# A change to a kernel

A Trainium2 kernel in raw Bass. Each change is traced through the code before it is run; then its result is given, and at the end why.

## The inputs

From the reference program:

~~~python
kernel_name = 'mk_flamingo_gated_d2_seqx_r8_5d1c3a'
~~~

The reference program's inputs, by name, type and shape:

~~~text
x: float32 [64, 64, 256]
ctx_2048: float32 [64, 64, 256]
g_xattn: float32 [2]
g_ffn: float32 [2]
L0_xattn_Wq: float32 [256, 256]
L0_xattn_bq: float32 [256]
L0_xattn_Wk: float32 [256, 256]
L0_xattn_bk: float32 [256]
L0_xattn_Wv: float32 [256, 256]
L0_xattn_bv: float32 [256]
L0_xattn_Wo: float32 [256, 256]
L0_xattn_bo: float32 [256]
L0_ffn_gate_w: float32 [16, 256]
L0_ffn_gate_b: float32 [16]
L0_ffn_w1: float32 [16, 176, 256]
L0_ffn_b1: float32 [16, 176]
L0_ffn_w2: float32 [16, 256, 176]
L0_ffn_b2: float32 [16, 256]
L0_ffn_w3: float32 [16, 176, 256]
L0_ffn_b3: float32 [16, 176]
L0_ffn_ws1: float32 [352, 256]
L0_ffn_bs1: float32 [352]
L0_ffn_ws2: float32 [256, 352]
L0_ffn_bs2: float32 [256]
L0_ffn_ws3: float32 [352, 256]
L0_ffn_bs3: float32 [352]
L1_xattn_w: float32 [256]
L1_xattn_u: float32 [256]
L1_ffn_gate_weight: float32 [64, 256]
L1_ffn_gate_up_weights: float32 [64, 256, 192]
L1_ffn_down_weights: float32 [64, 96, 256]
~~~

## The kernel

This version passes the check below. Parts that the changes do not touch are left out, as marked.

~~~python
from contextlib import ExitStack
import concourse.bass as bass
from concourse import mybir
F32 = mybir.dt.float32
BF16 = mybir.dt.bfloat16
I32 = mybir.dt.int32
U32 = mybir.dt.uint32
ALU = mybir.AluOpType
ACT = mybir.ActivationFunctionType
AX = mybir.AxisListType.X
P = 128
D = 256
# ... lines 13 to 31 left out
TD = 16
YB = 8
HB = 4
NB = TD // HB
# ... lines 36 to 39 left out
RS = NB
SUM_ROOM = 8
NB_OF = {"a": NB, "b": NB - 1}
ROUND = 12582912.0
VT = YB
# ... lines 45 to 53 left out
L0 = Layer("a", 16, 6, 176, 2, True)
L1 = Layer("b", 64, 8, 96, 1, False)
MT = max(L0.tiles, L1.tiles)
def flamingo(nc, x, ctxT, gates, wqkvT, bqkv, woT, bo, gate0T, gate0b, exp0, exp0b, sh1T, sh3T, sh2T, shb, bs2,
# ... lines 58 to 65 left out
    with ctx:
# ... lines 67 to 72 left out
        def sem(name):
            return ctx.enter_context(nc.semaphore(name))
# ... lines 75 to 82 left out
        before = sb("before", [P, P], BF16)
# ... lines 84 to 96 left out
        h_y = sb("h_y", [P, YB, D])
        e_xT = h_y[:].rearrange("p (s c a) d -> p s c (a d)", s=2, c=KC)
        ps = ctx.enter_context(nc.psum_tensor("ps", [P, 8, 512], F32))
# ... lines 100 to 138 left out
        with ExitStack() as st:
            s_ = sb_in(st)
            s_("h_x", [P, NB, HB, RW])
# ... lines 142 to 158 left out
        with ExitStack() as st:
            s_ = sb_in(st)
            s_("h_x", [P, NB, HB, RW])
# ... lines 162 to 164 left out
        with ExitStack() as st:
            s_ = sb_in(st)
            h_x = s_("h_x", [P, NB, HB, RW])
            h_ix = s_("h_ix", [P, NB * HB], I32)
            h_oh = s_("h_oh", [P, HB, CH1])
            h_mw = s_("h_mw", [P, HB, 2, CH1])
            h_sum = s_("h_sum", [P, NB, HB, 2])
# ... lines 172 to 181 left out
                w1_base = nc.sbuf_base
                w_all1 = s1("w_all1", [P, L1.E * L1.W])
                in_front = (nc.sbuf_top - big - w1_base) // (L1.W * 4)
            h_gu = s_("h_gu", [P, 2, 2 * L0.H])
            w_bias = s_("w_bias", [P, L0.E * 2 * L0.H])
            h_c = s_("h_c", [P, 2, L0.K * D])
            if nc.sbuf_base < g0_end:
                s_("gap", [P, (g0_end - nc.sbuf_base) // 4])
            w_all0 = s_("w_all0", [P, L0.E * L0.W])
            assert nc.sbuf_base <= nc.sbuf_top - big, (nc.sbuf_base, nc.sbuf_top - big)
        with ExitStack() as st:
            s_ = sb_in(st)
            s_("h_x", [P, NB, HB, RW])
            s_("routing", [P, (g1_end - nc.sbuf_base) // 4])
            w_n1 = s_("w_n1", [P, GT, D])
            w_wu = s_("w_wu", [P, 2 * KC])
            w_dec = s_("w_dec", [P, KC, GB, SEQ + 1])
            w_k = s_("w_k", [P, KC, GB, SEQ + 1])
            w_v = s_("w_v", [P, 2, KC, GS])
            w_o = s_("w_o", [P, KC, GB, SEQ + 1])
            minus = s_("minus", [P, P])
            w_a2 = s_("w_a2", [P, KC, GB, SEQ + 1])
            w_e2 = s_("w_e2", [P, KC, GB, SEQ + 1])
            w_ex = s_("w_ex", [P, KC, 2, GB, SEQ])
            w_ev = s_("w_ev", [P, GB, SEQ + 1])
            w_max = s_("w_max", [P, KC, GB, SEQ])
            w_p = s_("w_p", [P, KC, GB, SEQ + 1])
            w_q = s_("w_q", [P, KC, GB, SEQ + 1])
            w_n = s_("w_n", [P, KC, GB, SEQ])
            w_d = s_("w_d", [P, KC, GB, SEQ])
            w_m = s_("w_m", [P, GB, SEQ])
            w_y = s_("w_y", [P, KC, GB, SEQ])
            w_end = nc.sbuf_base
            k_a = s_("k_a", [P, GT, L0.K * D])
            assert nc.sbuf_base <= nc.sbuf_top - big, (nc.sbuf_base, nc.sbuf_top - big)
        with ExitStack() as st:
            s_ = sb_in(st)
            s_("h_x", [P, NB, HB, RW])
            c_a = s_("c_a", [P, GT, CHOICES * D])
            c_x = s_("c_x", [P, GT, D])
            assert nc.sbuf_base <= nc.sbuf_top - big
# ... lines 223 to 229 stand in the diff
        const_ready = sem("const_ready")
        tanh_done = sem("tanh_done")
        var_ready = sem("var_ready")
        std_ready = sem("std_ready")
        xn_ready = sem("xn_ready")
        tr_done = sem("tr_done")
        xT_ready = sem("xT_ready")
        ctx_in = [sem(f"ctx_in{s}") for s in range(2)]
        kv_done = sem("kv_done")
        kv_out = sem("kv_out")
        kv_st = [sem(f"kv_st{s}") for s in range(2)]
        q_done = sem("q_done")
        q_out = sem("q_out")
        q_st = sem("q_st")
        pad_zero = sem("pad_zero")
        kq_in = [sem(f"kq_in{s}") for s in range(2)]
        v_in = sem("v_in")
        sc_done = sem("sc_done")
        sub_done = sem("sub_done")
        exp_done = sem("exp_done")
        pt_done = sem("pt_done")
        pt_ready = sem("pt_ready")
        pv_done = sem("pv_done")
        o_done = sem("o_done")
        ot_done = sem("ot_done")
        ot_ready = sem("ot_ready")
        o_st = [sem(f"o_st{s}") for s in range(2)]
        o_in = [sem(f"o_in{s}") for s in range(2)]
        op_done = sem("op_done")
        d_in = sem("d_in")
        bo_in = sem("bo_in")
        gate_in = sem("gate_in")
        shared_in = sem("shared_in")
        void0_st = [sem(f"void0_st{s}") for s in range(2)]
        diag_zero = sem("diag_zero")
        front_free = sem("front_free")
        g_var = sem("g_var")
        g_std = sem("g_std")
        g_norm = sem("g_norm")
        g_tr = sem("g_tr")
        g_xT = sem("g_xT")
        g_logit = sem("g_logit")
        g_less = sem("g_less")
        g_exp = sem("g_exp")
        g_hot = sem("g_hot")
        g_rank = sem("g_rank")
        g_slot = sem("g_slot")
        tiles_done = sem("tiles_done")
        tiles_sum = sem("tiles_sum")
        sh_done = sem("sh_done")
        sh_silu = sem("sh_silu")
        sh_h = sem("sh_h")
        sh_z = sem("sh_z")
        sh_zu = sem("sh_zu")
        lay = {}
        for L in (L0, L1):
            n = L.name
            lay[n] = dict(
                row_st=[sem(f"row_st{n}{s}") for s in range(RS)],
                x_in=[sem(f"x_in{n}{s}") for s in range(NB_OF[n])],
                ix_ready=sem(f"ix_ready{n}"),
                t_done=sem(f"t_done{n}"),
                t_ready=sem(f"t_ready{n}"),
                u_done=sem(f"u_done{n}"),
                b_done=sem(f"b_done{n}"),
                s_done=sem(f"s_done{n}"),
                h_done=sem(f"h_done{n}"),
                ht_done=sem(f"ht_done{n}"),
                ht_ready=sem(f"ht_ready{n}"),
                d_done=sem(f"d_done{n}"),
# ... lines 300 to 305 stand in the diff
        c_in = [sem(f"c_in{j}") for j in range(GT)]
        c_done = sem("c_done")
        wk_y = sem("wk_y")
        wk_t = sem("wk_t")
        wk_less = sem("wk_less")
        wk_exp = sem("wk_exp")
        wk_scale = sem("wk_scale")
        g_scale = sem("g_scale")
        t_in = [sem(f"t_in{s}") for s in range(2)]
        t_done = sem("t_done")
        wk_yt = sem("wk_yt")
        wk_yu = sem("wk_yu")
        wk_v = [sem(f"wk_v{s}") for s in range(2)]
        wk_vu = sem("wk_vu")
        wk_in = sem("wk_in")
        wk_var = sem("wk_var")
        wk_std = sem("wk_std")
        wk_xn = sem("wk_xn")
        wk_tr = sem("wk_tr")
        wk_k = sem("wk_k")
        k_in = sem("k_in")
        k_done = sem("k_done")
        w_in = sem("w_in")
        x_st = sem("x_st")
        out_st = sem("out_st")
        void_in = sem("void_in")
        void1_st = sem("void1_st")
        block = ctx.enter_context(nc.Block())
        stages = ["A", "B", "G0", "H0", "M", "H1", "I1"]
        turn_bank = {"a": 2, "b": 4}
        logit_bank = {"a": 2, "b": 7}
        rank_bank = {"a": 3, "b": 7}
        spread = (2, 3, 6)
        done = {"a": 0, "b": NG}
        def tiles_of_groups(L, n):
            return NTOK // NG * L.K // P * n + L.E - 1
        SUM_PARTS = {"a": 6, "b": 5}
        sum_at = {"a": {}, "b": {}}
        place_a = {}
        room = {}
        j = 0
        for t in range(NT - GT):
# ... lines 348 to 359 left out
        halves = [h_x[:, NB - 1].rearrange("p j c -> p (j c)")[:, 0:CHOICES // 2 * D], s_b[:]]
# ... lines 361 to 378 left out
        def rows_landed(eng, L):
            for s in range(NB):
                eng.wait_ge(lay[L.name]["row_st"][s], 16 * GT * L.K * (NG // NB))
        def results_landed(eng, L):
            for s in range(YB):
                eng.wait_ge(lay[L.name]["y_st"][s], 16 * (L.tiles // YB))
        @block.sync
        def _(sp):
# ... lines 387 to 499 left out
            def token_in(t):
                if t % GT == 0:
                    n = tiles_of_groups(L1, t // GT + 1)
                    for s in range(YB):
                        sp.wait_ge(lay["b"]["y_st"][s], 16 * ((n - s + YB - 1) // YB))
# ... lines 505 to 516 left out
            def slots(L):
                q = lay[L.name]
# ... lines 519 to 521 left out
                if L is L1:
                    for t, step in sum_at["b"].items():
                        load_at.setdefault((step - SUM_ROOM + 3) // HB + nb - 1, []).append(t)
                n = L.tiles // HB
                for m in range(max(n, max(load_at, default=0) + 1)):
                    if m < n:
                        if m >= nb:
                            sp.wait_ge(q["t_done"], HB * (m - nb + 1) + 2)
                            sp.wait_ge(q["ix_ready"], m - nb + 1)
                        sp.dma_start(h_x[:, m % nb], rows[:, m * HB:(m + 1) * HB, :]).then_inc(q["x_in"][m % nb], 16)
                    if L is L0 and nb <= m < nb + L1.tiles // VT:
# ... lines 533 to 586 left out
        def _(pool):
# ... lines 588 to 606 left out
                    pool.memset(place[L.name][:, k:k + 1], float(1 << L.bits * k))
            count(tail[:, :, 1:CH1], [[P * CHOICES, NT], [1, CHOICES]], step=CHOICES)
            pool.drain().then_inc(const_ready, 4)
            pool.memset(k_diag[1][:], 0.0)
            pool.memset(v_diag[:], 0.0)
            pool.dma_start(void_d.rearrange("(n p) c -> p n c", p=P), voids).then_inc(void_in, 16)
            pool.wait_ge(void_in, 16)
            pool.memset(k_diag[0][:], 0.0)
            pool.drain().then_inc(diag_zero, 1)
            def default_copy(i):
                pool.dma_start(default_rows[i], default_tiles).then_inc(void_in, 16)
                pool.wait_ge(void_in, 16 * i + 32)
            for i in range(VOID_A):
                default_copy(i)
            end_stage(pool, "A")
            pool.wait_ge(tanh_done, 1)
            pool.wait_ge(bo_in, 16)
            pool.tensor_tensor(bo_row[:], bo_row[:], tgate[:, 0:1].to_broadcast([P, D]), ALU.mult)
            pool.drain()
            for t in range(0, NT, GT):
                pool.tensor_tensor(x_res[:, t:t + GT, :], x_res[:, t:t + GT, :],
                                   bo_row[:].unsqueeze(1).to_broadcast([P, GT, D]), ALU.add)
            for i in range(VOID_B):
                pool.wait_ge(sc_done, i + 1)
                default_copy(VOID_A + i)
            def numbers(L):
                count(r_l[L.name]["ie"][:], [[1, L.E]])
                pool.drain().then_inc(const_ready, 1)
            def dispatch(L):
                q = lay[L.name]
                for g in range(NG):
                    pool.wait_ge(g_slot, done[L.name] + g + 1)
                    if L is L0 and g >= 2:
                        voids_landed(pool, g)
                    for j in range(GT):
                        for k in range(L.K):
                            pool.indirect_dma_start(
                                xs_d[L.name], bass.IndirectOffsetOnAxis(ap=slot_of[:, g * GT + j, k:k + 1], axis=0),
                                h_x[:, g % NB, j, :], None).then_inc(q["row_st"][g % NB], 16)
            def experts(L):
                q = lay[L.name]
# ... lines 648 to 655 stand in the diff
                for b in range(0, L.tiles // TD):
                    body(b)
            pool.wait_ge(sc_done, NG)
            numbers(L0)
            end_stage(pool, "B")
            dispatch(L0)
            experts(L0)
            wait_stage(pool, "H0")
            dispatch(L1)
            experts(L1)
            results_landed(pool, L1)
            wait_stage(pool, "I1")
        @block.tensor
        def _(pe):
            for L in (L0, L1):
                for name in ("t_done", "u_done", "ht_done", "d_done"):
                    pe.sem_inc(lay[L.name][name], 2)
            def transposes(g):
                pe.wait_ge(xn_ready, g + 1)
                if g:
                    pe.wait_ge(xT_ready, g)
                for j in range(GT):
                    for c in range(KC):
                        m = pe.transpose(ps[:, c, j * P:(j + 1) * P], n_x[:, g % 2, j, c * P:(c + 1) * P], ident[:])
                m.then_inc(tr_done, 1)
            def projection(j, src):
                for c in range(KC):
                    m = pe.matmul(ps[:, 2 + j, :], a_w[:, (j // KC) * KC + c, (j % KC) * P:(j % KC) * P + P],
                                  src[:, c, :], start=(c == 0), stop=(c == KC - 1))
                return m
            def keys_and_values(g):
                pe.wait_ge(ctx_in[g % 2], 16 * (g // 2) + 16)
                for j in range(2 * KC):
                    if g:
                        pe.wait_ge(kv_out, 2 * KC * (g - 1) + j + 1)
                    projection(j, a_ctx[:, g % 2]).then_inc(kv_done, 1)
            def queries(g):
                pe.wait_ge(xT_ready, g + 1)
                for j in range(KC):
                    if g:
                        pe.wait_ge(q_out, KC * (g - 1) + j + 1)
# ... lines 697 to 716 left out
            def scores_of(g, s, b, used=True):
                pe.wait_ge(kq_in[s], 16 * 2 * TB * b + 16 * 2 * TB)
                if used:
# ... lines 720 to 770 left out
            def turned(L, g):
                pe.wait_ge(g_norm, done[L.name] + g + 1)
                for j in range(GT):
                    for c in range(KC):
                        m = pe.transpose(ps[:, turn_bank[L.name] + c, j * P:(j + 1) * P], h_x[:, g % NB, j, c * P:(c + 1) * P],
# ... lines 776 to 795 left out
            def experts_of_tiles(L, nth):
                pe.wait_ge(tiles_done, nth)
# ... lines 798 to 833 left out
            logits(L0, 1, e_g0)
            projected(2)
            ranks(L0, 1)
            pe.wait_ge(shared_in, 16 * 5)
            for g in range(NG):
                for q in range(3):
                    shared_up(g, q)
                if g + 2 < NG:
                    turned(L0, g + 2)
                if g + 3 < NG:
                    projected(g + 3)
                if g + 2 < NG:
                    logits(L0, g + 2, e_g0)
                if g and g + 1 < NG:
                    ranks(L0, g + 1)
                shared_down(g)
            experts_of_tiles(L0, 1)
            end_stage(pe, "G0")
            def experts(L, w_all):
                q = lay[L.name]
                h1 = L.H // L.NC
                def tr(i, s, b):
                    nb = NB_OF[L.name]
                    if s % HB == 0:
                        pe.wait_ge(q["x_in"][i // HB % nb], 16 * (i // HB // nb) + 16)
                    for c in range(KC):
                        m = pe.transpose(ps[:, s % 2, c * P:(c + 1) * P],
                                         h_x[:, i // HB % nb, s % HB, c * P:(c + 1) * P], ident[:])
                    m.then_inc(q["t_done"], 1)
                def up(i, s, e):
                    pe.wait_ge(q["t_ready"], i + 3)
                    for c in range(KC):
                        m = pe.matmul(ps[:, 2 + s % 2, 0:2 * L.H], h_xT[:, s % 2, c, :],
                                      w_all[:, bass.ds(e * L.W + c * 2 * L.H, 2 * L.H)],
                                      start=(c == 0), stop=(c == KC - 1))
                    m.then_inc(q["u_done"], 1)
                def turn(i, s):
                    pe.wait_ge(q["h_done"], i + 3)
                    for j in range(L.NC):
                        m = pe.transpose(ps[0:h1, 4 + s % 2, j * P:(j + 1) * P],
                                         h_h[:, s % 2, j * h1:(j + 1) * h1], ident[:])
# ... lines 875 to 881 stand in the diff
                                      w_all[0:w, bass.ds(e * L.W + L.up0 + j * D, D)],
                                      start=(j == 0), stop=(j == L.NC - 1))
                    m.then_inc(q["d_done"], 1)
                last = [None] * 4
                def body(b, first):
                    known = list(last)
                    for s in range(TD):
                        j = TD * b + s
                        tr(j, s, b)
                        if not (first and s < 1):
                            up(j - 1, (s - 1) % TD, known[s + 3])
                        if s % 4 == 0:
                            known += four_experts(pe, L, TD // 4 * b + s // 4)
                        if not (first and s < 2):
                            turn(j - 2, (s - 2) % TD)
                        if not (first and s < 3):
                            down(j - 3, (s - 3) % TD, known[s + 1])
                    last[:] = known[TD:]
                pe.wait_ge(w_in, 16 * w_count[L.name])
                body(0, True)
                for b in range(1, L.tiles // TD):
                    body(b, False)
                n = L.tiles
                known = last
                up(n - 1, (n - 1) % TD, known[3])
                turn(n - 2, (n - 2) % TD)
                down(n - 3, (n - 3) % TD, known[1])
                turn(n - 1, (n - 1) % TD)
                down(n - 2, (n - 2) % TD, known[2])
                down(n - 1, (n - 1) % TD, known[3])
            experts(L0, w_all0)
            end_stage(pe, "H0")
            def last_choices_summed():
                pe.wait_ge(k_in, 16)
                pe.wait_ge(wk_yu, 2)
                for h in range(2):
                    for k in range(L0.K):
                        m = pe.matmul(ps[:, h, :], ident[:], k_a[:, 2 * h:2 * h + 2, k * D:(k + 1) * D],
                                      start=(k == 0), stop=(k == L0.K - 1))
                m.then_inc(k_done, 1)
            def differences(g, c):
# ... lines 923 to 969 left out
        def _(act):
            act.sem_inc(ot_ready, 1)
            for s in range(2):
                act.sem_inc(o_st[s], 16)
            for L in (L0, L1):
                act.sem_inc(lay[L.name]["t_ready"], 2)
                act.sem_inc(lay[L.name]["ht_ready"], 2)
            act.sem_inc(lay["a"]["y_done"], YB)
# ... lines 978 to 1056 left out
                r_p = r_l[L.name]["p"]
                act.wait_ge(g_less, done[L.name] + g + 1)
                act.activation(r_p[:], r_p[:], ACT.Exp).then_inc(g_exp, 1)
            def shared_gate(g, q):
                n = 3 * g + q
                w = HSP[q]
                act.wait_ge(sh_done, n + 1)
                act.wait_ge(sh_h, n + 1)
                act.activation(e_sg[0:w, n % 2, :], ps[0:w, 4 + 2 * (n % 2), :], ACT.Silu, bias=e_b[0:w, q:q + 1])\
                   .then_inc(sh_silu, 1)
            results_out(NG - 2, 0, NG // 2 - 1)
            deviations(L0, 0)
            turned(L0, 0)
            results_out(NG - 1, 1, NG // 2 - 1)
            exponentials_of(L0, 0)
            end_stage(act, "B")
            def voids_in(g):
                if g >= 4:
                    voids_landed(act, g - 2)
                for i in range(voids_of(g), voids_of(g + 1)):
                    act.dma_start(default_rows[i], default_tiles).then_inc(void0_st[g % 2], 16)
            voids_in(2)
            deviations(L0, 1)
            turned(L0, 1)
            exponentials_of(L0, 1)
            voids_in(3)
            deviations(L0, 2)
            for g in range(NG):
                if g + 4 < NG:
                    voids_in(g + 4)
                for q in range(3):
                    shared_gate(g, q)
                if g + 2 < NG:
                    turned(L0, g + 2)
                if g + 3 < NG:
                    deviations(L0, g + 3)
                if g + 2 < NG:
                    exponentials_of(L0, g + 2)
            end_stage(act, "G0")
            def experts(L):
                q = lay[L.name]
# ... lines 1098 to 1104 stand in the diff
                    if L.bias:
# ... lines 1106 to 1117 stand in the diff
                    if t % GT == 0:
                        n = tiles_of_groups(L0, t // GT + 1)
                        for s in range(YB):
                            act.wait_ge(lay["a"]["y_st"][s], 16 * ((n - s + YB - 1) // YB))
                    if t >= 2:
                        act.wait_ge(t_done, t - 1)
                    act.dma_start(h_c[:, t % 2], y_tok[t // GT, :, t % GT, 0:L0.K * D]).then_inc(t_in[t % 2], 16)
                y_tok = y_d["a"][0:NTOK * CHOICES].rearrange("(g j p k) d -> g p j (k d)", j=GT, p=P, k=CHOICES)
                first_tokens = {step: t for t, step in sum_at["a"].items()} if L is L0 else {}
                def result(i):
                    s = i % TD
                    if i >= YB:
                        act.wait_ge(q["y_st"][s % YB], 16 * (i // YB))
# ... lines 1131 to 1142 stand in the diff
                        if not (first and s < 2):
                            turn(j - 2, (s - 2) % TD)
                        if j in first_tokens:
                            token_in(first_tokens[j])
                act.preload_act_table(ACT.Silu)
                for b in range(L.tiles // TD):
# ... lines 1149 to 1161 stand in the diff
                act.wait_ge(wk_var, n)
                act.activation(rstd[:, part], mean_v[:, part], ACT.Sqrt).then_inc(wk_std, 1)
            def scaled(g, dst):
                for j in range(GT):
                    t = g * GT + j
                    m = act.activation(dst[:, j, 0:D], x_res[:, t, :], ACT.Identity, bias=mean[:, t:t + 1],
                                       scale=rstd[:, t:t + 1])
                return m
            def keys_normalised(g):
                act.wait_ge(wk_scale, 2 if g == NG - 1 else 1)
                if g:
                    act.wait_ge(wk_tr, g)
                scaled(g, w_n1).then_inc(wk_xn, 1)
            def rows_normalised(g):
                act.wait_ge(g_scale, g + 1)
                scaled(g, h_x[:, g % NB]).then_inc(g_norm, 1)
            def keys_turned(g):
                act.wait_ge(wk_tr, g + 1)
                for c in range(KC):
                    m = act.copy(w_k[:, c, :, 1:SEQ + 1], ps[:, 4 + c, :].rearrange("p (b t) -> p b t", t=SEQ))
                m.then_inc(wk_k, 1)
            def decays(g, c):
                outs = (w_a2[:, c, :, 1:SEQ + 1], w_e2[:, c, :, 1:SEQ + 1], w_ex[:, c, 0], w_ex[:, c, 1])
                shifts = (w_wu[:, c:c + 1], None, None, w_wu[:, KC + c:KC + c + 1])
                for v in range(4):
                    n = 4 * (2 * g + c) + v
                    src = ps[:, spread[n % 3], :].rearrange("p (b t) -> p b t", t=SEQ)
                    act.wait_ge(wk_less, n + 1)
                    if shifts[v] is None:
                        act.activation(outs[v], src, ACT.Exp).then_inc(wk_exp, 1)
                    else:
                        act.activation(outs[v], src, ACT.Exp, bias=shifts[v]).then_inc(wk_exp, 1)
            key_deviations(1, slice(0, NT - GT))
            keys_normalised(0)
            keys_turned(0)
            act.wait_ge(wk_in, 48)
            for g in range(NG + 1):
                if g < NG:
                    decays(g, 0)
                    decays(g, 1)
                if g:
                    deviations(L1, g - 1)
                    rows_normalised(g - 1)
                    if g == 1:
                        results_landed(act, L0)
                    turned(L1, g - 1)
                    exponentials_of(L1, g - 1)
                if g == 3:
                    key_deviations(2, slice(NT - GT, NT))
                if g + 1 < NG:
                    keys_normalised(g + 1)
                    keys_turned(g + 1)
            end_stage(act, "M")
            experts(L1)
            end_stage(act, "H1")
            end_stage(act, "I1")
# ... lines 1218 to 1224 stand in the diff
                for j in range(GT):
                    t = g * GT + j
                    dve.bn_stats(stats[:, bass.ds(t, 1), :].rearrange("p a k -> p (a k)"),
                                 x_res[:, bass.ds(t, 1), :].rearrange("p a d -> p (a d)"))
            def moments(nth, have_stats=False):
                if not have_stats:
                    with dve.Fori(0, NG) as g:
                        group_stats(g)
                    dve.drain()
                dve.tensor_tensor(mean[:], stats[:, :, 1], stats[:, :, 4], ALU.add)
                dve.tensor_tensor(tmp_t[:], stats[:, :, 1], stats[:, :, 4], ALU.subtract)
                dve.tensor_tensor(mean_v[:], stats[:, :, 2], stats[:, :, 5], ALU.add)
                dve.drain()
                dve.tensor_scalar(mean[:], mean[:], 0.5, None, ALU.mult)
                dve.tensor_scalar(mean_v[:], mean_v[:], 1.0 / D, EPS, ALU.mult, ALU.add)
                dve.tensor_tensor(tmp_t[:], tmp_t[:], tmp_t[:], ALU.mult)
                dve.drain()
                dve.scalar_tensor_tensor(mean_v[:], tmp_t[:], 0.25, mean_v[:], ALU.mult, ALU.add)\
                   .then_inc(var_ready, 1)
                dve.wait_ge(std_ready, nth)
                dve.reciprocal(rstd[:], rstd[:])
                dve.drain()
            def normed(dst, t):
                return dve.tensor_scalar(dst, x_res[:, bass.ds(t, 1), :].rearrange("p a d -> p (a d)"),
                                         mean[:, bass.ds(t, 1)], rstd[:, bass.ds(t, 1)],
                                         ALU.subtract, ALU.mult)
            def norm_group(g):
                if g >= 2:
                    dve.wait_ge(tr_done, g - 1)
                for j in range(GT):
                    m = normed(n_x[:, g % 2, j, :], g * GT + j)
                m.then_inc(xn_ready, 1)
            for side in (slice(0, HEADS), slice(2 * HEADS, 3 * HEADS)):
                dve.memset(q_pad[0][:, side], 0.0)
            dve.drain().then_inc(pad_zero, 1)
            for q in range(4):
                dve.wait_ge(x_in[q], 16)
                for g in range(q * NG // 4, (q + 1) * NG // 4):
                    group_stats(g)
            dve.drain()
            moments(1, have_stats=True)
# ... lines 1266 to 1273 left out
            def less_maxima(g, s, used):
# ... lines 1275 to 1277 left out
                if used:
# ... lines 1279 to 1288 left out
            def normalised(g, s, used):
                dve.wait_ge(pv_done, g + 1)
                if used:
# ... lines 1292 to 1327 left out
            def normalised_rows(L, g):
                q = lay[L.name]
                part = slice(g * GT, g * GT + GT)
                if g >= NB:
                    dve.wait_ge(q["row_st"][g % NB], 16 * GT * L.K * (g // NB))
                dve.tensor_copy(h_x[:, g % NB, :, RW - CH1 - 1:RW], tail[:, part, :])
# ... lines 1334 to 1336 left out
                for j in range(GT):
                    t = g * GT + j
                    m = dve.tensor_scalar(h_x[:, g % NB, j, 0:D], x_res[:, t, :], mean[:, t:t + 1], rstd[:, t:t + 1],
# ... lines 1340 to 1349 left out
            def chosen_experts(L, g):
                r, shape, K = r_l[L.name], [P, GT, L.E], L.K
                ids = h_x[:, g % NB, :, D:D + CHOICES]
                weights = h_x[:, g % NB, :, D + CHOICES:D + CHOICES + K]
# ... lines 1354 to 1361 left out
                if L is L0:
# ... lines 1363 to 1370 left out
                if L is L0:
# ... lines 1372 to 1375 left out
                    dve.tensor_tensor(hot4[:], r["ie"][:].unsqueeze(1).unsqueeze(1).to_broadcast(four),
                                      h_x[:, g % NB, :, D:D + K].unsqueeze(3).to_broadcast(four), ALU.is_equal)
# ... lines 1378 to 1446 left out
            def tiles_of_experts(L, nth):
# ... lines 1448 to 1455 left out
                dve.wait_ge(tiles_sum, nth)
# ... lines 1457 to 1509 left out
            less_largest(L0, 0)
            dve.wait_ge(gate_in, 32)
            chosen_experts(L0, 0)
            slots_of(L0, 0)
            end_stage(dve, "B")
            attended(1)
            normalised_rows(L0, 1)
            less_largest(L0, 1)
            chosen_experts(L0, 1)
            slots_of(L0, 1)
            attended(2)
            normalised_rows(L0, 2)
            dve.wait_ge(shared_in, 16 * 5)
            for g in range(NG):
                for q in range(3):
                    shared_gated(g, q)
                if g + 3 < NG:
                    attended(g + 3)
                if g + 2 < NG:
                    less_largest(L0, g + 2)
                if g and g + 1 < NG:
                    slots_of(L0, g + 1)
                shared_added(g)
                if g + 2 < NG:
                    chosen_experts(L0, g + 2)
                if g + 3 < NG:
                    normalised_rows(L0, g + 3)
            tiles_of_experts(L0, 1)
            dve.drain().then_inc(front_free, 1)
            end_stage(dve, "G0")
            def experts(L):
                q = lay[L.name]
                nb = NB_OF[L.name]
                def compare(i):
                    slot = i // HB % nb
                    dve.wait_ge(q["x_in"][slot], 16 * (i // HB // nb) + 16)
                    dve.tensor_tensor(h_oh[:, :, 0:CHOICES], h_x[:, slot, :, D:D + CHOICES],
                                      tile_ef[:, bass.ds(i, HB)].unsqueeze(2).to_broadcast([P, HB, CHOICES]),
                                      ALU.is_equal)
                def pick(i):
                    dve.drain()
                    dve.tensor_tensor(h_mw[:], h_x[:, i // HB % nb, :, D + CHOICES:RW].rearrange("p j (v k) -> p j v k", v=2),
# ... lines 1552 to 1559 stand in the diff
                    dve.tensor_copy(h_ix[:, HB * m:HB * m + HB], h_sum[:, m, :, 1]).then_inc(q["ix_ready"], 1)
                    dve.drain()
                def hidden(i, s, e):
                    if L.bias:
                        dve.wait_ge(q["u_done"], i + 3)
                        dve.tensor_tensor(h_gu[:, s % 2, :], ps[:, 2 + s % 2, 0:2 * L.H],
                                          w_bias[:, bass.ds(e * 2 * L.H, 2 * L.H)], ALU.add).then_inc(q["b_done"], 1)
                        for t, part in adds_at.get(i, []):
# ... lines 1568 to 1581 stand in the diff
                       .then_inc(q["y_done"], 1)
                adds_at = {}
                if L is L0:
                    for (t, part), j in place_a.items():
                        adds_at.setdefault(j, []).append((t, part))
                else:
                    for t, step in sum_at["b"].items():
                        for part in range(SUM_PARTS["b"]):
                            adds_at.setdefault(step + part, []).append((t, part))
                def first_add_token(t, part):
                    c = h_c[:, t % 2]
                    if part < 2:
                        half, three = slice(part * 384, part * 384 + 384), slice(768 + part * 384, 1152 + part * 384)
                        dve.wait_ge(t_in[t % 2], 16 * (t // 2) + 16)
                        dve.tensor_tensor(c[:, half], c[:, half], c[:, three], ALU.add)
                    elif part < 4:
                        dve.drain()
                        dve.tensor_tensor(c[:, 0:D], c[:, 0:D], c[:, (part - 1) * D:part * D], ALU.add)
                    elif part == 4:
                        dve.drain()
                        dve.scalar_tensor_tensor(x_res[:, t, :], c[:, 0:D], tgate[:, 2:3], x_res[:, t, :],
                                                 ALU.mult, ALU.add).then_inc(t_done, 1)
                    else:
                        dve.drain()
                        dve.bn_stats(stats[:, t, :], x_res[:, t, :])
                def add_token(t, part):
                    gate = tgate[:, 3:4]
                    x_t = s_x[:, t % 2, :]
                    if part < 2:
                        a = halves[part]
                        dve.wait_ge(s_in[part], 16 * t + 16)
                        dve.tensor_tensor(a[:, 0:2 * D], a[:, 0:2 * D], a[:, 2 * D:4 * D], ALU.add)
                    elif part == 2:
                        dve.drain()
                        dve.tensor_tensor(halves[0][:, 0:2 * D], halves[0][:, 0:2 * D], halves[1][:, 0:2 * D], ALU.add)
                    elif part == 3:
                        dve.drain()
                        dve.tensor_tensor(halves[0][:, 0:D], halves[0][:, 0:D], halves[0][:, D:2 * D], ALU.add)
                    else:
                        dve.wait_ge(sx_in, 16 * t + 16)
                        dve.drain()
                        dve.scalar_tensor_tensor(x_t, halves[0][:, 0:D], gate, x_t, ALU.mult, ALU.add)\
                           .then_inc(s_done, 1)
                last = [None] * 4
                def body(b, first):
                    known = last + [None] * TD
                    for s in range(TD):
                        j = TD * b + s
                        if not (first and s < 1):
# ... lines 1631 to 1637 stand in the diff
                            compare(j)
                        elif s % HB == 1:
                            pick(j)
                        elif s % HB == 2:
                            place_of(s // HB, j // HB)
                        if L is L1:
                            for t, part in adds_at.get(j, []):
                                add_token(t, part)
                    last[:] = known[TD:]
                dve.memset(h_oh[:], 1.0)
                dve.drain()
                body(0, True)
                for b in range(1, L.tiles // TD):
# ... lines 1651 to 1662 stand in the diff
                            for t, part in adds_at[j]:
                                first_add_token(t, part)
            dve.memset(h_hT[:], 1.0)
            dve.wait_ge(in_sem, 16 * n_load["H0"])
            dve.drain()
            experts(L0)
            moments_from_stats(slice(0, NT - GT), wk_var)
            end_stage(dve, "H0")
            def last_choices_added():
                g = NG - 1
                dve.wait_ge(k_done, 1)
                dve.scalar_tensor_tensor(group_of(g, x_res), ps[:, 0:2, :].rearrange("p a n -> p (a n)"),
                                         tgate[:, 2:3], group_of(g, x_res), ALU.mult, ALU.add)
                dve.drain()
                moments_of(g, wk_var)
            def scale_of(part):
                dve.reciprocal(rstd[:, part], rstd[:, part])
                dve.drain()
                return dve.scalar_tensor_tensor(mean[:, part], mean[:, part], -1.0, rstd[:, part], ALU.mult, ALU.mult)
            def key_scales(n, part):
                dve.wait_ge(wk_std, n)
                scale_of(part).then_inc(wk_scale, 1)
            def row_scales(g):
                part = slice(g * GT, g * GT + GT)
                if g >= NB:
                    dve.wait_ge(lay["b"]["row_st"][g % NB], 16 * GT * L1.K * (g // NB))
                dve.tensor_copy(h_x[:, g % NB, :, RW - CH1 - 1:RW], tail[:, part, :])
                dve.wait_ge(g_std, NG + g + 1)
                scale_of(part).then_inc(g_scale, 1)
            def flat(ap):
                return ap.rearrange("p b t -> p (b t)")
            def exponents(g, c):
                dve.drain()
                if c == 0:
                    dve.wait_ge(wk_k, g + 1)
                if g:
                    dve.wait_ge(wk_less, 4 * (2 * (g - 1) + c + 1))
                dve.tensor_tensor_scan(flat(w_o[:, c]), flat(w_dec[:, c]), flat(w_k[:, c]), 0.0, ALU.add, ALU.max)
                dve.drain()
                dve.scalar_tensor_tensor(w_max[:, c], w_k[:, c, :, 1:SEQ + 1], w_wu[:, KC + c:KC + c + 1],
                                         w_o[:, c, :, 0:SEQ], ALU.add, ALU.max).then_inc(wk_t, 1)
# ... lines 1704 to 1844 left out
~~~

## The check

Each version is built for the chip and then run in the instruction-level simulator with its race detector on. The run must end, and the outputs must be finite and agree with the reference within bounds. A version can fail by a data race, a semaphore race, a deadlock, NaN or inf, wrong values, a read of memory that it has not written, or a refusal by the build. The simulator fills memory that was never written with NaN and refuses most reads of bytes that still belong to an earlier tile.

## Change 1, to the kernel above

~~~diff
--- before.py
+++ after.py
@@ -223,7 +223,6 @@
         free_first = -(-(w_end - w1_base) // (L1.W * 4))
         weight_parts = [(free_first, in_front), (0, free_first), (in_front, L1.E)]
         stage_done = sem("stage_done")
-        spacer = sem("spacer")
         in_sem = sem("in_sem")
         in_count = [0]
         x_in = [sem(f"x_in{q}") for q in range(4)]
@@ -300,6 +299,7 @@
                 y_done=sem(f"y_done{n}"),
                 y_st=[sem(f"y_st{n}{s}") for s in range(YB)],
             )
+        y_odd = sem("y_odd")
         s_in = [sem(f"s_in{h}") for h in range(2)]
         sx_in = sem("sx_in")
         s_done = sem("s_done")
@@ -648,8 +648,10 @@
                 def body(b):
                     for s in range(TD):
                         i = TD * b + s
-                        pool.wait_ge(q["y_done"], i + YB + 1)
-                        pool.sem_inc(spacer, 1)
+                        if L is L0:
+                            pool.wait_ge(q["y_done"], i + YB + 1)
+                        else:
+                            pool.wait_ge((q["y_done"], y_odd)[i % 2], i // 2 + 1)
                         pool.indirect_dma_start(
                             y_d[L.name], bass.IndirectOffsetOnAxis(ap=h_ix[:, s:s + 1], axis=0),
                             h_y[:, s % YB, :], None).then_inc(q["y_st"][s % YB], 16)
@@ -875,7 +877,6 @@
                     m.then_inc(q["ht_done"], 1)
                 def down(i, s, e):
                     pe.wait_ge(q["ht_ready"], i + 3)
-                    pe.wait_ge(q["y_done"], i + YB - 1)
                     for j in range(L.NC):
                         w = h1 + (1 if L.bias and j == 0 else 0)
                         m = pe.matmul(ps[:, 6 + s % 2, 0:D], h_hT[0:w, s % 2, j, :],
@@ -1098,7 +1099,6 @@
                 h1 = L.H // L.NC
                 def tr(i, s):
                     act.wait_ge(q["t_done"], i + 3)
-                    act.wait_ge(q["u_done"], i + 1)
                     act.copy(h_xT[:, s % 2].rearrange("p c n -> p (c n)"), ps[:, s % 2, 0:D])\
                        .then_inc(q["t_ready"], 1)
                 def gate(i, s):
@@ -1106,12 +1106,10 @@
                         act.wait_ge(q["b_done"], i + 1)
                     else:
                         act.wait_ge(q["u_done"], i + 3)
-                    act.wait_ge(q["h_done"], i + 1)
                     src = h_gu[:, s % 2, 0:L.H] if L.bias else ps[:, 2 + s % 2, 0:L.H]
                     act.activation(h_sg[:, s % 2, 0:L.H], src, ACT.Silu).then_inc(q["s_done"], 1)
                 def turn(i, s):
                     act.wait_ge(q["ht_done"], i + 3)
-                    act.wait_ge(q["d_done"], i + 1)
                     act.copy(h_hT[0:h1, s % 2, 0:L.NC, :].rearrange("p j n -> p (j n)"),
                              ps[0:h1, 4 + s % 2, 0:L.NC * P]).then_inc(q["ht_ready"], 1)
                 def token_in(t):
@@ -1131,12 +1129,12 @@
                     act.wait_ge(q["ix_ready"], i // HB + 1)
                     act.wait_ge(q["d_done"], i + 3)
                     act.activation(h_y[:, s % YB, :], ps[:, 6 + s % 2, 0:D], ACT.Copy,
-                                   scale=h_sum[:, s // HB, s % HB, 0:1]).then_inc(q["y_done"], 1)
+                                   scale=h_sum[:, s // HB, s % HB, 0:1]).then_inc(q["y_done"] if L is L0 else y_odd, 1)
                 def body(b, first):
                     for s in range(TD):
                         j = TD * b + s
                         tr(j, s)
-                        if L is L0 and j >= 4:
+                        if j >= 4 and (L is L0 or j % 2):
                             result(j - 4)
                         if not (first and s < 1):
                             gate(j - 1, (s - 1) % TD)
@@ -1149,13 +1147,14 @@
                     body(b, b == 0)
                 n = L.tiles
                 gate(n - 1, (n - 1) % TD)
-                turn(n - 2, (n - 2) % TD)
                 if L is L0:
                     result(n - 4)
+                turn(n - 2, (n - 2) % TD)
+                result(n - 3)
                 turn(n - 1, (n - 1) % TD)
                 if L is L0:
-                    for i in range(n - 3, n):
-                        result(i)
+                    result(n - 2)
+                result(n - 1)
             experts(L0)
             end_stage(act, "H0")
             def key_deviations(n, part):
@@ -1218,7 +1217,6 @@
         @block.vector
         def _(dve):
             dve.sem_inc(sh_h, 2)
-            dve.sem_inc(lay["b"]["y_done"], YB)
             for L in (L0, L1):
                 dve.sem_inc(lay[L.name]["h_done"], 2)
             def group_stats(g):
@@ -1552,8 +1550,11 @@
                                       h_oh[:].unsqueeze(2).to_broadcast([P, HB, 2, CH1]), ALU.mult)
                 def place_of(m, nth):
                     dve.drain()
-                    if L is L0 and nth >= NB:
-                        dve.wait_ge(q["y_done"], YB + HB * (nth - 1))
+                    if nth >= NB:
+                        if L is L0:
+                            dve.wait_ge(q["y_done"], YB + HB * (nth - 1))
+                        else:
+                            dve.wait_ge(y_odd, HB // 2 * (nth - 1))
                     dve.reduce_sum(h_sum[:, m].rearrange("p j v -> p (j v)"),
                                    h_mw[:].rearrange("p j v k -> p (j v) k"), AX)
                     dve.drain()
@@ -1568,14 +1569,12 @@
                             first_add_token(t, part)
                         dve.drain()
                     src = h_gu[:, s % 2, L.H:2 * L.H] if L.bias else ps[:, 2 + s % 2, L.H:2 * L.H]
-                    dve.wait_ge(q["ht_done"], i + 1)
                     dve.wait_ge(q["s_done"], i + 1)
                     dve.tensor_tensor(h_h[:, s % 2, 0:L.H], src, h_sg[:, s % 2, 0:L.H], ALU.mult)\
                        .then_inc(q["h_done"], 1)
                 def result(i, s, used):
                     if used is not None:
                         dve.wait_ge(q["y_st"][s % YB], 16 * used)
-                        dve.sem_inc(spacer, 1)
                     dve.wait_ge(q["d_done"], i + 3)
                     dve.tensor_scalar(h_y[:, s % YB, :], ps[:, 6 + s % 2, 0:D],
                                       h_sum[:, s // HB, s % HB, 0:1], None, ALU.mult)\
@@ -1631,7 +1630,7 @@
                             hidden(j - 1, (s - 1) % TD, known[s + 3])
                         if L.bias and s % 4 == 0:
                             known[s + 4:s + 8] = four_experts(dve, L, TD // 4 * b + s // 4)
-                        if L is L1 and not (first and s < 3):
+                        if L is L1 and s % 2 and not (first and s < 3):
                             used = TD // YB * b + (s - 3) // YB
                             result(j - 3, (s - 3) % TD, None if first and s < 3 + YB else used)
                         if s % HB == 0:
@@ -1651,12 +1650,9 @@
                     body(b, False)
                 n = L.tiles
                 used = n // YB - 1
-                if L is L1:
-                    result(n - 3, (n - 3) % TD, used)
                 hidden(n - 1, (n - 1) % TD, last[3])
                 if L is L1:
                     result(n - 2, (n - 2) % TD, used)
-                    result(n - 1, (n - 1) % TD, used)
                 if L is L0:
                     for j in sorted(adds_at):
                         if j >= n:
~~~

### Trace

1. Hunks in order.
 - `spacer` is deleted and `y_odd` is created.
 - Pool, layer b: tile i waits `(y_done, y_odd)[i % 2] >= i//2+1`. Layer a keeps its wait. The spacer increment goes.
 - PE `down` loses its `y_done` wait (banks 6, 7).
 - ACT `tr`, `gate` and `turn` lose the waits on `u_done`, `h_done` and `d_done` (h_xT, h_sg, h_hT).
 - ACT `result` now runs odd tiles of layer b into h_y and increments `y_odd`. Its tail is reordered.
 - DVE drops the start credit YB on b's `y_done`, and `place_of` gains a `y_odd` wait for b.
 - `hidden` loses `ht_done` (h_h). DVE `result` keeps even tiles only, tail included.

2. Does each tile of layer b get exactly one result? DVE runs `result(j - 3, ...)` at odd s from s=3: j=3 gives 0, j=5 gives 2, j=n-1 gives n-4, and the tail gives n-2. ACT runs `result(j - 4)` at odd j>=4: j=5 gives 1, j=7 gives 3, j=n-1 gives n-5, and the tail gives n-3 and n-1. All tiles are covered once. For layer a, the body ends at n-5 and the tail does n-4, n-3, n-2, n-1.

3. Counts. Without the credit, b's `y_done` after tile 0 is 1, and Pool tile 0 asks for 1. Tile 1 asks `y_odd` for 1. Tile 16 asks `y_done` for 9, which is the ninth even result. Layer a still holds `act.sem_inc(lay["a"]["y_done"], YB)`, so i+9 matches. Each of b's two semaphores has one incrementing engine, so no foreign increment can meet a wait.

4. h_y reuse. ACT tile 9 waits `y_st[1] >= 16`, the store of tile 1. DVE s=11 is tile 8 with used = 8//8 = 1. DVE b=1, s=1 is tile 14 with used = 2 + (-2)//8 = 1, the store of tile 6. Odd slots belong to ACT and even slots to DVE, so they do not meet.

5. Does ACT read h_sum after it is written? `act.wait_ge(q["ix_ready"], i // HB + 1)` stands in `result`. `ix_ready` rides on the copy after a drain that follows `reduce_sum`. The same chain carries h_ix to Pool through `y_odd`. The scale is a [P,1] SBUF pointer and the source is PSUM, a form that layer a already runs; the ScalarE page allows pointer scale and PSUM input.

6. Are h_sum and h_ix rewritten too early in layer b? `place_of` with nth=4 overwrites the columns of tiles 0 to 3. It waits `y_odd >= 6`, so ACT has finished tile 11, whose wait on `y_st[3] >= 16` proves that the store of tile 3 landed; tile 9 did so for tile 1. ACT's reads of h_sum for tiles 1 and 3 are earlier still. Even tiles: at j=18 DVE has run result(14) at j=17, and result(8) and result(10) waited for stores 0 and 2. In general `2*(nth-1)` means odd tiles through 4nth-5, hence stores through 4nth-13, exactly the last column needed.

7. PE `down(i)` without `y_done`: what keeps it behind result(i-2), which reads the same bank?
 - ACT case (all of a, odd i of b): `down` waits `ht_ready >= i+3`, ACT's turn(i), run at step i+2. In that step result(j-4) = result(i-2) comes before turn(j-2). ScalarE is a strict FIFO, and both instructions carry completion increments. In the tail, a has result(n-4) before turn(n-2), and both layers have result(n-3) before turn(n-1).
 - DVE case (even i of b): hidden(i) is at DVE step i+1 but precedes result(i-2) in that step, so `ht_ready` for i alone does not order the pair.

8. Following that DVE case further: PE step i+3 runs tr(i+3), up(i+2), turn(i+1), down(i). turn(i+1) waits `h_done >= i+4`, which is hidden(i+1) at DVE step i+2, after result(i-2) at step i+1. For i=2: result(0) at DVE step 3, hidden(3) at step 4, turn(3) then down(2) at PE step 5. In the tail, result(n-4) is in DVE's last trip, hidden(n-1) follows, PE's turn(n-1) waits on it, and down(n-2) comes after. Thus `pe.wait_ge(q["h_done"], i + 3)` inside the neighbouring `turn` keeps bank 6 apart.

9. ACT `tr(i)` without `u_done`: it must not overwrite h_xT[i%2] before up(i-2) has read it. It waits `t_done >= i+3`, PE's tr(i) in step i; up(i-2) is in step i-1. The PSUM page states that matmuls start and complete in program order. h_xT is free.

10. ACT `gate(i)` without `h_done`: h_sg[i%2] was read by hidden(i-2). Layer a waits `b_done >= i+1`, from the bias add in hidden(i), later on DVE than that product. Layer b waits `u_done >= i+3`, up(i) in PE step i+1; turn(i-2) in PE step i waited for hidden(i-2). The same link protects banks 2 and 3.

11. ACT `turn(i)` without `d_done`: PE's turn(i) is in step i+2 and down(i-2) in step i+1. The PE tail runs down(n-3) before turn(n-1). h_hT is free.

12. DVE `hidden(i)` without `ht_done`: h_h[i%2] must have been read by PE's turn(i-2). hidden waits on `s_done`, which rests on up(i), and in layer a DVE waits `u_done` itself; turn(i-2) precedes up(i) on PE. Banks 4 and 5: PE's turn(i) follows down(i-2), which waited for ACT's turn(i-2).

13. Could the new waits hang? At `place_of` nth=4, j=18, DVE has passed hidden(17), which needed ACT's gate(17) at ACT step 18, while result(11) was at ACT step 15; so `y_odd >= 6` is already met. ACT result(5) at step 9 needs `ix_ready` 2, from DVE step 6, and down(5) at PE step 8, which needs only turn(5), at ACT step 7, and hidden(6). ACT result(9) needs the store of tile 1, for which Pool needs results 0 and 1 only. Tail of b on ACT: turn(n-2), then result(n-3) on down(n-3), which PE issues after turn(n-2) and before turn(n-1). DVE runs hidden(n-1) before result(n-2), and PE needs that order. No cycle appears.

14. First use in H1. ACT's result(1) needs down(1), which needs DVE's hidden(1) from layer b, so DVE has left M. ACT itself ran `results_landed(act, L0)` in M, so old h_y stores have landed. PE's old `y_done` wait at tiles 0 and 1 was met by the credit alone and protected nothing.

15. The spacer increments were waited on by no printed line. Other uses of `spacer`, or of b's `y_done` with the old credit, could stand only in left-out lines; the printed text shows none.

16. Weighing: every removed wait is implied by another chain, and the split has matching counts. The riskiest new access is PE's down(i) into bank 6 after DVE's result(i-2), closed by `pe.wait_ge(q["h_done"], i + 3)` in turn(i+1) just before it. Next is h_ix reuse, closed by `dve.wait_ge(y_odd, HB // 2 * (nth - 1))`. The forecast is that the version will pass.

Verdict before the run: it passes the check (chance of passing: 86 in 100).

### Result

The version passed the check.

## Why change 1 passed

A near version failed with a data race:

~~~text
PsumBankConflict: PSUM bank conflict (core 0): PE WRITE(ps) and the earlier Activation READ(ps) both use PSUM bank 6, partitions 0-31, and nothing orders them: the earlier instruction is Activation instruction #1042 and engine PE is only synchronized with Activation instructions through #1041.
Prior Instruction I-28571 : ACT Activation wait:S[d_donea]>=207 out=[dt.float32@h_y_1_set+1024:[[2048, 128], [1, 256]]] in=[dt.float32@ps_set+3072:[[4096, 128], [1, 256]], 0, dt.float32@h_sum_1_set+24:[[32, 128], [1, 1]], 0] func=ActivationFunctionType.Copy  update:S[y_donea]++1
[cut]
~~~

From that version to this one:

~~~diff
--- before.py
+++ after.py
@@ -1148,7 +1148,7 @@
                 n = L.tiles
                 gate(n - 1, (n - 1) % TD)
-                turn(n - 2, (n - 2) % TD)
                 if L is L0:
                     result(n - 4)
+                turn(n - 2, (n - 2) % TD)
                 result(n - 3)
                 turn(n - 1, (n - 1) % TD)
~~~

The weakest place is PSUM bank 6 at the end of layer a. The change deletes `pe.wait_ge(q["y_done"], i + YB - 1)` from `down`, so only `ht_ready` keeps PE's next write behind ACT's read of that bank in `result`. This works because ACT issues `result(i-2)` before `turn(i)`, whose `ht_ready` increment PE awaits. In the loop, `result(j - 4)` stands before `turn(j - 2)`; in the tail, `result(n - 4)` now stands before `turn(n - 2)`.

The near version had those two tail calls the other way round. The message names an ACT read of bank 6 with `wait:S[d_donea]>=207`. As `result` waits for `i + 3`, this is tile 204, in h_y slot 4 (offset 1024). The PE instruction is not named; it is likely `down(n - 2)`, with tile 204 as n-4. PE was synchronized only through #1041, likely `turn(n - 2)`, one short of the read at #1042.

In the kernel before the change `turn` also came first, but `down(n - 2)` waited for `y_done` of n+5: the credit of 8 plus results 0 to n-4. The deciding rule comes from the message and code: with no drain or barrier between, PE is ordered only through the latest ACT instruction whose increment it awaited, itself or by a chain of waits through another engine. The PSUM page makes such an overlap a hardware error.

The trace in hindsight. The forecast was right. Step 7 decided it: it places `result(i-2)` before `turn(i)` in loop and tail; the near version keeps that order in the loop and lacks it for `result(n - 4)` in the tail. Step 8 closes the DVE-read case through `turn(i+1)`.

Step 13 is false where it says down(5) "needs only turn(5), at ACT step 7, and hidden(6)": in that same PE step `up(7)` comes first and waits for `t_ready` of 10, and `tr(8)` waits for `x_in`. ACT's tr(7) is in its step 7, so the conclusion of no cycle stands.

Step 15 leaves left-out uses of `spacer` and of the old credit open; the pass settles that doubt for the simulator. Nothing here was run on a chip.

To carry over. When a direct wait on a PSUM reader is removed and a later increment of the same engine must cover it, check that the read is issued before that increment in the loop and, separately, in the hand-written tail.
